# A change to a kernel

A Trainium2 kernel in raw Bass. Each change is traced through the code before it is run; then its result is given, and at the end why.

## The inputs

From the reference program:

~~~python
kernel_name = 'mk_seq_postln_d1_jaxref_r8_668b85'
~~~

The reference program's inputs, by name, type and shape:

~~~text
L0_attn_x: float32 [1, 2048, 128]
L0_attn_q_proj_weight: float32 [128, 128]
L0_attn_k_proj_weight: float32 [128, 128]
L0_attn_v_proj_weight: float32 [128, 128]
L0_attn_o_proj_weight: float32 [128, 128]
L0_ffn_ln1_w: float32 [128]
L0_ffn_ln1_b: float32 [128]
L0_ffn_w_qkv: float32 [128, 384]
L0_ffn_w_proj: float32 [128, 128]
L0_ffn_ln2_w: float32 [128]
L0_ffn_ln2_b: float32 [128]
L0_ffn_gate_w: float32 [128, 8]
L0_ffn_gate_b: float32 [8]
L0_ffn_w1: float32 [8, 128, 512]
L0_ffn_w2: float32 [8, 512, 128]
~~~

## The kernel

This version passes the check below.

~~~python
from contextlib import ExitStack
import numpy as np
import concourse.bass as bass
from concourse import mybir
ALU = mybir.AluOpType
ACT = mybir.ActivationFunctionType
AX = mybir.AxisListType
F32 = mybir.dt.float32
BF16 = mybir.dt.bfloat16
U32 = mybir.dt.uint32
I32 = mybir.dt.int32
S = 2048
D = 128
H = 16
DK = D // H
E = 8
HID = 4 * D
EPS = 1e-5
THETA = 10000.0
P = 128
NP = 3
ROWS = NP * NP * DK
SHIFT_ROW = 96
KR = SHIFT_ROW + 1
BLK = 512
NB = S // BLK
TB = BLK // P
G = 4
HG = H // G
SCALE = float(1.0 / np.sqrt(DK))
VW = DK + 1
NSUB = 64
RING = 4
UNDER = 64.0 / SCALE
SPAN = 124.0 / SCALE
def steps_of(causal, qb):
    return TB * (qb + 1) if causal else S // P
def first_step(causal, qb):
    return sum(G * steps_of(causal, b) for b in range(qb))
def build(nc, xT_d, x_d, wa_d, wo_d, wqkv_d, wproj_d, ln1w_d, ln1b_d, ln2w_d, ln2b_d, gw_d, gb_d,
          w1_d, w2_d, cos_d, sin_d, ident_d, blk_d, esel_d, cmask_d, iota_d, out_d):
    ctx = ExitStack()
    with ctx:
        def sb(name, shape, dt=F32):
            return ctx.enter_context(nc.sbuf_tensor(name, shape, dt))
        def sem(name):
            return ctx.enter_context(nc.semaphore(name))
        KA = sb("keys_rows", [P, H * S], BF16)
        QA = sb("query_rows", [P, 2 * H * BLK], BF16)
        q3 = sb("q_parts", [P, NP, S], BF16)
        k3 = sb("k_parts", [P, 2, NP, BLK], BF16)
        V = sb("values", [P, (S // P) * H * VW])
        vring = sb("values_ring", [P, RING, HG, 32])
        Pr = sb("probs", [P, 2, HG, BLK])
        xn = sb("x_rows", [P, S // P, D])
        xT = sb("x_cols", [P, S])
        wa = sb("w_attn1", [P, 5 * D])
        wo = sb("w_out1", [P, D])
        wqkv = sb("w_attn2", [P, 3 * D])
        wproj = sb("w_out2", [P, D])
        cos = sb("cos", [P, S])
        sin = sb("sin", [P, S])
        qa = sb("q_work", [P, BLK])
        qb_ = sb("q_work2", [P, BLK])
        ka = sb("k_work", [P, BLK])
        kb_ = sb("k_work2", [P, BLK])
        sq = sb("squares", [P, 3, BLK], BF16)
        accs, attT = qb_, kb_
        zb = sb("z_rows", [P, TB, D])
        att = sb("attn_rows", [P, TB, D])
        ident = sb("ident", [P, P])
        blkf = sb("blk_f", [P, H])
        blk = sb("blk", [P, H], BF16)
        cmask = sb("cmask", [P, P])
        masked = sb("masked", [P, P])
        ln = sb("ln_wb", [P, 4])
        gw = sb("gate_w", [P, E])
        gb = sb("gate_b", [P, E])
        iota = sb("iota", [P, E])
        kblk = sb("k_blockdiag", [P, H * NSUB], BF16)
        rec = sb("recip", [P, TB, HG])
        mnat = sb("row_max", [P, TB, H])
        mpart = sb("row_max_parts", [P, 2])
        lnat = sb("row_low", [P, S // P, H])
        nq2 = sb("q_norms", [H, S], BF16)
        kmx = sb("k_norm_max", [H, 4])
        oks = sb("row_ok", [H, 4])
        negc = sb("neg_shift", [H, S], BF16)
        negf = sb("neg_shift_final", [H, BLK], BF16)
        ones16 = sb("ones16", [H, 1])
        flags = sb("flags", [1, 2 * NB], I32)
        st = sb("ln_stats", [P, TB, 6])
        mv = sb("ln_meanvar", [P, TB, 2])
        nw = sb("ln_newton", [P, 4, TB])
        kaf, qaf = KA[:, :].bitcast(F32), QA[:, :].bitcast(F32)
        w1s = kaf[:, 0:E * HID].rearrange("p (e n) -> p e n", e=E)
        w2s = kaf[:, E * HID:2 * E * HID].rearrange("p (e c d) -> p e c d", e=E, c=TB)
        xe = kaf[:, 2 * E * HID:3 * E * HID].rearrange("p (e t) -> p e t", e=E)
        ms = KA[:, 6 * E * HID:7 * E * HID].rearrange("p (e t) -> p e t", e=E)
        hid = qaf[:, 0:TB * BLK].rearrange("p (c t) -> p c t", c=TB)
        he = qaf[:, TB * BLK:2 * TB * BLK].rearrange("p (c t) -> p c t", c=TB)
        lT, uT, cT = (Pr[0:H, 1, n, :] for n in (1, 2, 3))
        yb = Pr[:, 0, 0, :].rearrange("p (i d) -> p i d", i=TB)
        hT = Pr[:, 0, 1, :]
        yT = Pr[:, 0, 2, :]
        ob = Pr[:, 0, 3, :].rearrange("p (i d) -> p i d", i=TB)
        lg = Pr[:, 1, 0, 0:TB * E].rearrange("p (i e) -> p i e", i=TB)
        mx8 = Pr[:, 1, 0, 64:64 + TB * 8].rearrange("p (i e) -> p i e", i=TB)
        ix8 = Pr[:, 1, 0, 128:128 + TB * 8].bitcast(U32).rearrange("p (i e) -> p i e", i=TB)
        ixf = Pr[:, 1, 0, 192:192 + TB]
        oh = Pr[:, 1, 0, 256:256 + TB * E].rearrange("p (i e) -> p i e", i=TB)
        ohT = Pr[0:E, 1, 1, :].bitcast(BF16)[:, 0:BLK]
        eself = qaf[0:E, 6144:6144 + E * P]
        esel = QA[0:E, 14336:14336 + E * P]
        k_scratch = nc.dram_tensor("k_scratch", (2, NB, NP, DK, H, BLK), BF16, kind="Internal").ap()
        q_scratch = nc.dram_tensor("q_scratch", (2, NB, NP, DK, H, BLK), BF16, kind="Internal").ap()
        ps = ctx.enter_context(nc.psum_tensor("ps", [P, 8, BLK], F32))
        psS = ps[:, 0:4, :]
        acc = ps[:, 4, :]
        psT = ps[:, 5, :]
        ld_a, ld_w, ld_x, ld_m, ld_e = (sem(n) for n in ("ld_a", "ld_w", "ld_x", "ld_m", "ld_e"))
        ld_b = [sem(f"ld_b{b}") for b in range(NB)]
        init, scratch_out = sem("init"), sem("scratch_out")
        dch, pch = sem("dve_chain"), sem("pool_chain")
        A = {}
        for a in (1, 2):
            s = {}
            for n in ("q_proj", "k_proj", "v_proj", "q_taken", "k_taken", "v_taken", "k_mid", "q_split",
                      "k_split", "sq_q", "sq_k", "norm_mm", "norm_taken", "kmx", "root", "ok", "ok_mm", "flag",
                      "low_mm", "low_taken", "lowT", "final",
                      "S", "exp", "pv", "v", "dg", "dg_seen", "evac", "recip", "pt", "norm", "post_t", "post_e", "post_p", "post_x"):
                s[n] = sem(f"a{a}_{n}")
            for n in ("k_rows", "q_rows", "c_row", "gen_s", "gen_f"):
                s[n] = [sem(f"a{a}_{n}{b}") for b in range(NB)]
            A[a] = s
        A[2]["hT"], A[2]["zT"] = sem("a2_hT"), sem("a2_zT")
        m_z, m_zT, m_h, m_g, m_oh, m_ohT, m_ohTs = (sem(f"m_{n}") for n in ("z", "zT", "h", "g", "oh", "ohT", "ohTs"))
        m_mk, m_ms, m_xe, m_pre, m_hid, m_he, m_hd, m_yT, m_yn, m_out, m_done = (
            sem(f"m_{n}") for n in ("mk", "ms", "xe", "pre", "hid", "he", "hd", "yT", "yn", "out", "done"))
        KAv = KA[:, :].rearrange("p (h t) -> p h t", h=H)
        QAv = QA[:, :].rearrange("p (s h t) -> p s h t", s=2, h=H)
        Vv = V[:, :].rearrange("p (k h w) -> p k h w", h=H, w=VW)
        block = ctx.enter_context(nc.Block())
        @block.sync
        def _(sp):
            sp.dma_start(wa[:, :], wa_d).then_inc(ld_a, 16)
            for b in range(NB):
                c = slice(b * BLK, (b + 1) * BLK)
                sp.dma_start(xT[:, c], xT_d[:, c]).then_inc(ld_b[b], 16)
                sp.dma_start(cos[:, c], cos_d[:, c]).then_inc(ld_b[b], 16)
                sp.dma_start(sin[:, c], sin_d[:, c]).then_inc(ld_b[b], 16)
            for t, s in ((blkf, blk_d), (cmask, cmask_d), (ident, ident_d), (wo, wo_d), (wqkv, wqkv_d),
                         (wproj, wproj_d), (gw, gw_d), (iota, iota_d), (gb, gb_d)):
                sp.dma_start(t[:, :], s).then_inc(ld_w, 16)
            for n, s in enumerate((ln1w_d, ln1b_d, ln2w_d, ln2b_d)):
                sp.dma_start(ln[:, n:n + 1], s).then_inc(ld_w, 16)
            sp.dma_start(xn[:, :, :], x_d.rearrange("(t p) d -> p t d", p=P)).then_inc(ld_x, 16)
            parts_out = [0]
            def out_and_in(parts, scratch):
                sp.dma_start(scratch.rearrange("j d h t -> (d h) j t"), parts).then_inc(scratch_out, 16)
                parts_out[0] += 16
                sp.wait_ge(scratch_out, parts_out[0])
                return scratch.rearrange("j d h t -> (j d) h t")
            def key_rows(a, b):
                sp.wait_ge(A[a]["k_split"], b + 1)
                src = out_and_in(k3[:, b % 2], k_scratch[a - 1, b])
                for i in range(NP):
                    for j in range(NP):
                        r = (i * NP + j) * DK
                        sp.dma_start(KAv[r:r + DK, :, b * BLK:(b + 1) * BLK], src[i * DK:(i + 1) * DK]
                                     ).then_inc(A[a]["k_rows"][b], 16)
            def query_rows(a, b):
                sp.wait_ge(A[a]["q_split"], b + 1)
                src = out_and_in(q3[:, :, b * BLK:(b + 1) * BLK], q_scratch[a - 1, b])
                for i in range(NP):
                    r = i * NP * DK
                    sp.dma_start(QAv[r:r + NP * DK, b % 2, :, :], src).then_inc(A[a]["q_rows"][b], 16)
            def shift_row(a, b):
                sp.wait_ge(A[a]["final"], b + 1)
                sp.dma_start(QAv[SHIFT_ROW:SHIFT_ROW + 1, b % 2, :, :], negf[:, :]).then_inc(A[a]["c_row"][b], 16)
            for a in (1, 2):
                causal = a == 1
                if a == 1:
                    sp.wait_ge(init, 3)
                else:
                    sp.wait_ge(A[1]["S"], 2 * first_step(True, NB))
                for b in range(NB):
                    key_rows(a, b)
                    if b < 2:
                        query_rows(a, b)
                shift_row(a, 0)
                for b in range(1, NB):
                    if b >= 2:
                        sp.wait_ge(A[a]["S"], 2 * first_step(causal, b - 1))
                        query_rows(a, b)
                    shift_row(a, b)
            sp.wait_ge(A[2]["S"], 2 * first_step(False, NB))
            sp.dma_start(w1s, w1_d.rearrange("e p n -> p e n")).then_inc(ld_m, 16)
            sp.dma_start(w2s, w2_d.rearrange("e (c p) d -> p e c d", p=P)).then_inc(ld_m, 16)
            sp.dma_start(eself, esel_d).then_inc(ld_e, 16)
            for b in range(NB):
                sp.wait_ge(m_out, b + 1)
                sp.dma_start(out_d[b * BLK:(b + 1) * BLK, :].rearrange("(i p) d -> p i d", p=P), ob
                             ).then_inc(m_done, 16)
                sp.wait_ge(m_done, 16 * (b + 1))
        @block.tensor
        def _(pe):
            def mm(out, l, r, start=True, stop=True):
                return nc.tensor.matmul(out, l, r, start=start, stop=stop, skip_group_check=True)
            def project(a, b):
                s = A[a]
                if a == 1:
                    pe.wait_ge(ld_b[b], 48)
                    src, w = xT[:, b * BLK:(b + 1) * BLK], wa
                    cols = ((0, 0, "q_proj"), (1, 1, "q_proj"), (2, 2, "k_proj"), (3, 3, "k_proj"))
                    vcol = 4
                else:
                    pe.wait_ge(s["hT"], b + 1)
                    src, w = hT, wqkv
                    cols = ((0, 0, "q_proj"), (1, 2, "k_proj"))
                    vcol = 2
                for n, bank, done in cols:
                    pe.wait_ge(s["q_taken" if done[0] == "q" else "k_taken"], b)
                    mm(ps[:, bank, :], w[:, n * D:(n + 1) * D], src).then_inc(s[done], 1)
                pe.wait_ge(s["v_taken"], b)
                for i in range(TB):
                    last = mm(ps[:, 4, i * D:(i + 1) * D], src[:, i * P:(i + 1) * P], w[:, vcol * D:(vcol + 1) * D])
                last.then_inc(s["v_proj"], 1)
            def norms(a, b):
                s = A[a]
                if a == 1 and b == 0:
                    pe.wait_ge(init, 3)
                pe.wait_ge(s["sq_q"], b + 1)
                pe.wait_ge(s["sq_k"], b + 1)
                pe.wait_ge(s["norm_taken"], b)
                mm(ps[0:H, 5, :], blk[:, :], sq[:, 0, :])
                last = mm(ps[0:H, 6, :], blk[:, :], sq[:, 1, :])
                if a == 1:
                    last = mm(ps[0:H, 7, :], blk[:, :], sq[:, 2, :])
                last.then_inc(s["norm_mm"], 1)
            def lows(b):
                s = A[2]
                for i in range(TB):
                    t = b * TB + i
                    if t == 0:
                        pe.wait_ge(s["low_taken"], 1)
                    pe.wait_ge(s["low_taken"], t + 1)
                    for c in range(H * NSUB // BLK):
                        last = mm(ps[:, c, :], q3[:, 0, t * P:(t + 1) * P], kblk[:, c * BLK:(c + 1) * BLK])
                    last.then_inc(s["low_mm"], 1)
                pe.wait_ge(s["low_taken"], (b + 1) * TB + 1)
                pe.wait_ge(s["lowT"], 2 * b)
                for i in range(TB):
                    last = nc.tensor.transpose(ps[0:H, 7, i * P:(i + 1) * P], lnat[:, b * TB + i, :], ident[:, :])
                last.then_inc(s["lowT"], 1)
            def count_ok(a, b):
                pe.wait_ge(A[a]["ok"], b + 1)
                mm(ps[0:1, 5, 0:1], oks[:, 2:3], ones16[:, :]).then_inc(A[a]["ok_mm"], 1)
            def general(a, qb, base):
                s = A[a]
                pe.wait_ge(s["flag"], qb + 1)
                bad = pe.value_load(flags[0:1, (a - 1) * NB + qb:(a - 1) * NB + qb + 1], min_val=0, max_val=H)
                with pe.If(bad != 0):
                    for b in range(qb + 1 if a == 1 else NB):
                        pe.wait_ge(s["k_rows"][b], 16 * NP * NP)
                    pe.wait_ge(s["q_rows"][qb], 16 * NP)
                    pe.wait_ge(s["exp"], 2 * base + 2)
                    with pe.Fori(0, H) as h:
                        for i in range(TB):
                            nk = qb * BLK + (i + 1) * P if a == 1 else S
                            pe.wait_ge(s["gen_f"][qb], h * TB + i + 1)
                            for c in range(0, nk, BLK):
                                n = min(BLK, nk - c)
                                last = mm(ps[:, c // BLK, 0:n],
                                          QA[0:ROWS, bass.ds(h * BLK + (qb % 2) * H * BLK + i * P, P)],
                                          KA[0:ROWS, bass.ds(h * S + c, n)])
                            last.then_inc(s["gen_s"][qb], 1)
                    pe.wait_ge(s["gen_f"][qb], H * TB + 1)
                    for i in range(TB):
                        last = nc.tensor.transpose(ps[0:H, 7, i * P:(i + 1) * P], mnat[:, i, :], ident[:, :])
                    last.then_inc(s["gen_s"][qb], 1)
            def scores(s, slot, g, kt_at, i, t, lo):
                for p in range(2):
                    pe.wait_ge(s["exp"], 2 * t + p + 1)
                    for hh in range(2):
                        h = g * HG + 2 * p + hh
                        last = mm(ps[:, 2 * p + hh, lo:BLK], KA[0:KR, bass.ds(h * S + kt_at, P)],
                                  QA[0:KR, bass.ds(h * BLK + slot * H * BLK + lo, BLK - lo)])
                    last.then_inc(s["S"], 1)
            def values(a, i, t, lo, start, stop, n, cut=None):
                s = A[a]
                pe.wait_ge(s["v"], t + 1)
                pe.wait_ge(s["exp"], 2 * t + 4)
                if cut is not None:
                    pe.wait_ge(s["dg"], cut)
                if start:
                    pe.wait_ge(s["evac"], n)
                for hh in range(HG):
                    last = mm(acc[32 * hh:32 * hh + 32, lo:BLK], vring[:, i, hh, :], Pr[:, i % 2, hh, lo:BLK],
                              start=start, stop=stop)
                last.then_inc(s["pv"], 1)
            def turn(a, n):
                s = A[a]
                pe.wait_ge(s["evac"], n + 1)
                for i in range(TB):
                    last = nc.tensor.transpose(psT[:, i * P:(i + 1) * P], accs[:, i * P:(i + 1) * P], ident[:, :])
                last.then_inc(s["pt"], 1)
            def post_turn(a, qb):
                s = A[a]
                pe.wait_ge(s["norm"], G * (qb + 1))
                pe.wait_ge(s["post_e"], qb)
                for i in range(TB):
                    last = nc.tensor.transpose(ps[:, 6, i * P:(i + 1) * P], att[:, i, :], ident[:, :])
                last.then_inc(s["post_t"], 1)
            def post_project(a, qb):
                s = A[a]
                pe.wait_ge(s["post_e"], qb + 1)
                pe.wait_ge(s["post_x"], qb)
                for i in range(TB):
                    last = mm(ps[:, 7, i * D:(i + 1) * D], attT[:, i * P:(i + 1) * P], (wo if a == 1 else wproj)[:, :])
                last.then_inc(s["post_p"], 1)
            def group(a, qb, g, n, unrolled):
                s = A[a]
                causal = a == 1
                T = steps_of(causal, qb)
                base = first_step(causal, qb)
                t0 = base + g * T
                full = qb if causal else NB
                first = unrolled
                def block_steps(kb, diag, opening):
                    for i in range(TB):
                        lo = i * P if diag else 0
                        t = t0 + kb * TB + i
                        scores(s, qb % 2, g, kb * BLK + i * P, i, t, lo)
                        if opening and i == 0:
                            if not first:
                                values(a, TB - 1, t - 1, (TB - 1) * P if causal else 0, False, True, n,
                                       n * TB if causal else None)
                        else:
                            j = (i - 1) % TB
                            cut = diag and i > 0
                            values(a, j, t - 1, j * P if cut else 0, opening and i == 1, False, n,
                                   n * TB + i if cut else None)
                        if opening and i == 2:
                            if not first:
                                turn(a, n - 1)
                            elif qb > 0:
                                turn(a, n - 1)
                        if first and qb > 0:
                            if (kb, i) == (1, 0):
                                post_turn(a, qb - 1)
                            if (kb, i) == (1, 2):
                                post_project(a, qb - 1)
                block_steps(0, full == 0, True)
                if full > 1:
                    if unrolled:
                        for kb in range(1, full):
                            block_steps(kb, False, False)
                    else:
                        with pe.Fori(1, full) as kb:
                            block_steps(kb, False, False)
                if causal and full > 0:
                    block_steps(full, True, False)
            def attention(a):
                causal = a == 1
                s = A[a]
                general(a, 0, 0)
                for qb in range(NB):
                    base = first_step(causal, qb)
                    T = steps_of(causal, qb)
                    if causal:
                        pe.wait_ge(s["k_rows"][qb], 16 * NP * NP)
                    elif qb == 0:
                        for b in range(NB):
                            pe.wait_ge(s["k_rows"][b], 16 * NP * NP)
                    pe.wait_ge(s["q_rows"][qb], 16 * NP)
                    pe.wait_ge(s["c_row"][qb], 16)
                    group(a, qb, 0, G * qb, True)
                    if qb + 1 < NB:
                        general(a, qb + 1, base + T)
                    with pe.Fori(1, G) as g:
                        group(a, qb, g, G * qb + g, False)
                    values(a, TB - 1, base + G * T - 1, (TB - 1) * P if causal else 0, False, True, 0,
                           G * (qb + 1) * TB if causal else None)
                turn(a, G * NB - 1)
                post_turn(a, NB - 1)
                post_project(a, NB - 1)
            pe.wait_ge(ld_a, 16)
            for b in range(NB):
                project(1, b)
                norms(1, b)
                count_ok(1, b)
            attention(1)
            for b in range(NB):
                pe.wait_ge(A[2]["zT"], 2 * b + 1)
                for i in range(TB):
                    last = nc.tensor.transpose(psT[:, i * P:(i + 1) * P], zb[:, i, :], ident[:, :])
                last.then_inc(A[2]["zT"], 1)
                project(2, b)
                norms(2, b)
            for b in range(NB):
                lows(b)
                count_ok(2, b)
            attention(2)
            pe.wait_ge(ld_m, 32)
            for b in range(NB):
                pe.wait_ge(m_z, b + 1)
                for i in range(TB):
                    last = nc.tensor.transpose(psT[:, i * P:(i + 1) * P], zb[:, i, :], ident[:, :])
                last.then_inc(m_zT, 1)
                pe.wait_ge(m_h, b + 1)
                for i in range(TB):
                    last = mm(ps[:, 6, i * E:(i + 1) * E], hT[:, i * P:(i + 1) * P], gw[:, :])
                last.then_inc(m_g, 1)
                pe.wait_ge(m_oh, b + 1)
                for i in range(TB):
                    last = nc.tensor.transpose(ps[0:E, 7, i * P:(i + 1) * P], oh[:, i, :], ident[:, :])
                last.then_inc(m_ohT, 1)
                pe.wait_ge(m_ohTs, b + 1)
                for e in range(E):
                    pe.wait_ge(m_ms, b * E + max(0, e - 1))
                    mm(ps[:, 5 + e % 2, :], esel[:, e * P:(e + 1) * P], ohT).then_inc(m_mk, 1)
                for c in range(TB):
                    pe.wait_ge(m_hid, b * TB)
                    for e in range(E):
                        if c == 0:
                            pe.wait_ge(m_xe, b * E + e + 1)
                        last = mm(ps[:, c, :], w1s[:, e, c * P:(c + 1) * P], xe[:, e, :], e == 0, e == E - 1)
                    last.then_inc(m_pre, 1)
                for c in range(TB):
                    for e in range(E):
                        n = b * TB * E + c * E + e
                        pe.wait_ge(m_he, n + 1)
                        mm(ps[:, 4, :], w2s[:, e, c, :], he[:, n % TB, :], c == 0 and e == 0,
                           c == TB - 1 and e == E - 1).then_inc(m_hd, 1)
                pe.wait_ge(m_yT, b + 1)
                for i in range(TB):
                    last = nc.tensor.transpose(ps[:, 7, i * P:(i + 1) * P], yT[:, i * P:(i + 1) * P], ident[:, :])
                last.then_inc(m_yn, 1)
        @block.scalar
        def _(act):
            def taken(a, b):
                s = A[a]
                if a == 2:
                    act.wait_ge(s["k_proj"], b + 1)
                    act.wait_ge(s["k_mid"], b)
                    nc.scalar.activation(ka[:, :], ps[:, 2, :], ACT.Copy).then_inc(s["k_taken"], 1)
                act.wait_ge(s["v_proj"], b + 1)
                nc.scalar.activation(Vv[:, b * TB:(b + 1) * TB, :, 0:DK],
                                     ps[:, 4, :].rearrange("p (i h d) -> p i h d", i=TB, h=H),
                                     ACT.Copy).then_inc(s["v_taken"], 1)
            def root(a, b):
                act.wait_ge(A[a]["kmx"], b + 1)
                nc.scalar.activation(uT[:, :], nq2[:, b * BLK:(b + 1) * BLK], ACT.Sqrt,
                                     scale=kmx[:, 2:3]).then_inc(A[a]["root"], 1)
            def exps(a, qb, g, kb, diag):
                s = A[a]
                causal = a == 1
                t0 = first_step(causal, qb) + g * steps_of(causal, qb) + kb * TB
                for i in range(TB):
                    lo = i * P if diag else 0
                    t = t0 + i
                    act.wait_ge(s["pv"], t + 3)
                    for p in range(2):
                        act.wait_ge(s["S"], 2 * t + p + 1)
                        nc.scalar.activation(Pr[:, i % 2, 2 * p:2 * p + 2, lo:BLK], ps[:, 2 * p:2 * p + 2, lo:BLK],
                                             ACT.Exp, scale=SCALE).then_inc(s["exp"], 1)
            def attention(a):
                causal = a == 1
                for qb in range(NB):
                    full = qb if causal else NB
                    with act.Fori(0, G) as g:
                        if full:
                            with act.Fori(0, full) as kb:
                                exps(a, qb, g, kb, False)
                        if causal:
                            exps(a, qb, g, full, True)
            act.wait_ge(init, 3)
            for b in range(NB):
                taken(1, b)
                root(1, b)
            attention(1)
            for b in range(NB):
                taken(2, b)
            for b in range(NB):
                root(2, b)
            attention(2)
            for b in range(NB):
                for e in range(E):
                    act.wait_ge(m_mk, b * E + e + 1)
                    act.wait_ge(m_hd, b * TB * E)
                    nc.scalar.activation(ms[:, e, :], ps[:, 5 + e % 2, :], ACT.Copy).then_inc(m_ms, 1)
                for c in range(TB):
                    act.wait_ge(m_pre, b * TB + c + 1)
                    nc.scalar.activation(hid[:, c, :], ps[:, c, :], ACT.Gelu_apprx_tanh).then_inc(m_hid, 1)
        @block.gpsimd
        def _(pool):
            chain = [0]
            def link(ins):
                chain[0] += 1
                ins.then_inc(pch, 1)
                pool.wait_ge(pch, chain[0])
            def split_k(a, b):
                s = A[a]
                pool.wait_ge(s["k_taken"], b + 1)
                if b >= 2:
                    pool.wait_ge(s["k_rows"][b - 2], 16 * NP * NP)
                elif a == 2:
                    pool.wait_ge(A[1]["k_rows"][b + 2], 16 * NP * NP)
                if a == 1:
                    link(nc.gpsimd.tensor_tensor(ka[:, :], ka[:, :], kb_[:, :], ALU.add))
                kk = k3[:, b % 2]
                link(nc.gpsimd.tensor_copy(kk[:, 0, :], ka[:, :]))
                if b:
                    pool.wait_ge(s["norm_mm"], b)
                elif a == 2:
                    pool.wait_ge(A[1]["norm_mm"], NB)
                nc.gpsimd.tensor_tensor(sq[:, 1, :], ka[:, :], ka[:, :], ALU.mult).then_inc(s["sq_k"], 1)
                pool.wait_ge(s["sq_k"], b + 1)
                link(nc.gpsimd.tensor_tensor(ka[:, :], ka[:, :], kk[:, 0, :], ALU.subtract))
                link(nc.gpsimd.tensor_copy(kk[:, 1, :], ka[:, :]))
                nc.gpsimd.tensor_tensor(kk[:, 2, :], ka[:, :], kk[:, 1, :], ALU.subtract).then_inc(s["k_split"], 1)
                pool.wait_ge(s["k_split"], b + 1)
                pool.sem_inc(s["k_mid"], 1)
            def ring(a, qb, g, kb, diag):
                s = A[a]
                causal = a == 1
                t0 = first_step(causal, qb) + g * steps_of(causal, qb) + kb * TB
                for i in range(TB):
                    t = t0 + i
                    pool.wait_ge(s["pv"], t + 1)
                    nc.gpsimd.tensor_copy(
                        vring[:, i, :, 0:VW],
                        V[:, bass.ds((kb * TB + i) * H * VW + g * HG * VW, HG * VW)].rearrange("p (h w) -> p h w", h=HG)
                    ).then_inc(s["v"], 1)
                    if causal and diag:
                        pool.wait_ge(s["exp"], 2 * t + 4)
                        pool.sem_inc(s["dg_seen"], 1)
                        cut = Pr[:, i % 2, :, i * P:(i + 1) * P]
                        nc.gpsimd.affine_select(out=cut, in_=cut, compare_op=ALU.is_ge, fill=0.0, base=0,
                                                pattern=[[0, HG], [1, P]], channel_multiplier=-1).then_inc(s["dg"], 1)
            link(nc.gpsimd.memset(V[:, :], 1.0))
            link(nc.gpsimd.memset(vring[:, :, :, :], 0.0))
            nc.gpsimd.memset(qaf[64:P, :], 0.0).then_inc(init, 1)
            for a in (1, 2):
                pool.sem_inc(A[a]["pv"], RING)
                pool.sem_inc(A[a]["exp"], 2)
            for a in (1, 2):
                for b in range(NB):
                    split_k(a, b)
                causal = a == 1
                for b in range(NB):
                    pool.wait_ge(A[a]["v_taken"], b + 1)
                for qb in range(NB):
                    full = qb if causal else NB
                    with pool.Fori(0, G) as g:
                        if full:
                            with pool.Fori(0, full) as kb:
                                ring(a, qb, g, kb, False)
                        if causal:
                            ring(a, qb, g, full, True)
            for b in range(NB):
                for e in range(E):
                    pool.wait_ge(m_ms, b * E + e + 1)
                    if e == 0:
                        pool.wait_ge(m_h, b + 1)
                        pool.wait_ge(m_pre, b * TB)
                    nc.gpsimd.tensor_tensor(xe[:, e, :], hT, ms[:, e, :], ALU.mult).then_inc(m_xe, 1)
        @block.vector
        def _(dve):
            chain = [0]
            def link(ins):
                chain[0] += 1
                ins.then_inc(dch, 1)
                dve.wait_ge(dch, chain[0])
            tt, ts = nc.vector.tensor_tensor, nc.vector.tensor_scalar
            def layernorm(dst, src):
                for i in range(TB):
                    ins = nc.vector.bn_stats(st[:, i, :], src[:, i, :])
                link(ins)
                for i in range(TB):
                    ins = nc.vector.bn_aggr(mv[:, i, :], st[:, i, :])
                link(ins)
                v, y, h, t = (nw[:, n, :] for n in range(4))
                link(ts(v, mv[:, :, 1], EPS, None, ALU.add))
                link(ts(y.bitcast(I32), v.bitcast(I32), -0.5, 1597463007.0, ALU.mult, ALU.add))
                link(ts(h, v, -0.5, None, ALU.mult))
                for _ in range(4):
                    link(tt(t, y, y, ALU.mult))
                    link(tt(t, t, h, ALU.mult))
                    link(nc.vector.scalar_tensor_tensor(out=y, in0=t, scalar=1.5, in1=y, op0=ALU.add, op1=ALU.mult))
                for i in range(TB):
                    ins = ts(dst[:, i, :], src[:, i, :], mv[:, i, 0:1], nw[:, 1, i:i + 1], ALU.subtract, ALU.mult)
                return ins
            def split_q(a, b):
                s = A[a]
                c = slice(b * BLK, (b + 1) * BLK)
                if a == 1:
                    dve.wait_ge(ld_b[b], 48)
                    dve.wait_ge(s["q_proj"], 2 * b + 2)
                    tt(qa[:, :], ps[:, 0, :], cos[:, c], ALU.mult)
                    tt(qb_[:, :], ps[:, 1, :], sin[:, c], ALU.mult).then_inc(s["q_taken"], 1)
                    dve.wait_ge(s["k_proj"], 2 * b + 2)
                    dve.wait_ge(s["k_mid"], b)
                    tt(ka[:, :], ps[:, 2, :], cos[:, c], ALU.mult)
                    tt(kb_[:, :], ps[:, 3, :], sin[:, c], ALU.mult).then_inc(s["k_taken"], 1)
                    dve.wait_ge(s["q_taken"], b + 1)
                    link(tt(qa[:, :], qa[:, :], qb_[:, :], ALU.add))
                else:
                    dve.wait_ge(s["q_proj"], b + 1)
                    nc.vector.tensor_copy(qa[:, :], ps[:, 0, :]).then_inc(s["q_taken"], 1)
                    dve.wait_ge(s["q_taken"], b + 1)
                link(nc.vector.tensor_copy(q3[:, 0, c], qa[:, :]))
                if b:
                    dve.wait_ge(s["norm_mm"], b)
                elif a == 2:
                    dve.wait_ge(A[1]["norm_mm"], NB)
                link(tt(sq[:, 0, :], qa[:, :], qa[:, :], ALU.mult))
                link(tt(qa[:, :], qa[:, :], q3[:, 0, c], ALU.subtract))
                link(nc.vector.tensor_copy(q3[:, 1, c], qa[:, :]))
                tt(q3[:, 2, c], qa[:, :], q3[:, 1, c], ALU.subtract).then_inc(s["q_split"], 1)
                dve.wait_ge(s["k_split"], b + 1)
                if a == 1:
                    tt(sq[:, 2, :], q3[:, 0, c], k3[:, b % 2, 0, :], ALU.mult).then_inc(s["sq_q"], 1)
                else:
                    if b == 0:
                        tt(kblk[:, :].rearrange("p (h t) -> p h t", h=H),
                           k3[:, 0, 0, 0:NSUB].unsqueeze(1).to_broadcast([P, H, NSUB]),
                           blk[:, :].unsqueeze(2).to_broadcast([P, H, NSUB]), ALU.mult).then_inc(s["low_taken"], 1)
                    nc.vector.tensor_copy(oks[:, 3:4], ones16[:, :]).then_inc(s["sq_q"], 1)
            def take_norms(a, b):
                s = A[a]
                c = slice(b * BLK, (b + 1) * BLK)
                dve.wait_ge(s["norm_mm"], b + 1)
                if b:
                    dve.wait_ge(s["root"], b) if a == 1 else None
                nc.vector.tensor_copy(nq2[:, c], ps[0:H, 5, :])
                link(nc.vector.tensor_reduce(kmx[:, 1 if b else 0:2 if b else 1], ps[0:H, 6, :], AX.X, ALU.max))
                if b:
                    link(tt(kmx[:, 0:1], kmx[:, 0:1], kmx[:, 1:2], ALU.max))
                if a == 1:
                    link(nc.vector.tensor_copy(lT[:, :], ps[0:H, 7, :]))
                ins = ts(kmx[:, 2:3], kmx[:, 0:1], 1.03, 1e-20, ALU.mult, ALU.add)
                ins.then_inc(s["norm_taken"], 1)
                dve.wait_ge(s["norm_taken"], b + 1)
            def shift(a, b):
                s = A[a]
                c = slice(b * BLK, (b + 1) * BLK)
                dve.sem_inc(s["kmx"], 1)
                dve.wait_ge(s["root"], b + 1)
                link(nc.vector.scalar_tensor_tensor(out=cT[:, :], in0=uT[:, :], scalar=-UNDER, in1=lT[:, :],
                                                    op0=ALU.add, op1=ALU.max))
                link(ts(negc[:, c], cT[:, :], -1.0, None, ALU.mult))
                link(tt(uT[:, :], uT[:, :], lT[:, :], ALU.subtract))
                link(nc.vector.scalar_tensor_tensor(out=cT[:, :], in0=nq2[:, c], scalar=1e-10, in1=uT[:, :],
                                                    op0=ALU.mult, op1=ALU.max))
                link(ts(kmx[:, 3:4], kmx[:, 0:1], 1e-10, None, ALU.mult))
                link(ts(cT[:, :], cT[:, :], kmx[:, 3:4], SPAN, ALU.max, ALU.is_le))
                link(nc.vector.tensor_reduce(oks[:, 0:1], cT[:, :], AX.X, ALU.min))
                ts(oks[:, 2:3], oks[:, 0:1], -1.0, 1.0, ALU.mult, ALU.add).then_inc(s["ok"], 1)
                dve.wait_ge(s["ok_mm"], b + 1)
                nc.vector.tensor_copy(flags[0:1, (a - 1) * NB + b:(a - 1) * NB + b + 1], ps[0:1, 5, 0:1]
                                      ).then_inc(s["flag"], 1)
            def lows(b):
                s = A[2]
                for i in range(TB):
                    t = b * TB + i
                    dve.wait_ge(s["low_mm"], t + 1)
                    nc.vector.tensor_reduce(lnat[:, t, :],
                                            ps[:, 0:2, :].rearrange("p b (h t) -> p (b h) t", t=NSUB),
                                            AX.X, ALU.max).then_inc(s["low_taken"], 1)
                dve.wait_ge(s["lowT"], 2 * b + 1)
                nc.vector.tensor_copy(lT[:, :], ps[0:H, 7, :]).then_inc(s["lowT"], 1)
                dve.wait_ge(s["lowT"], 2 * b + 2)
            def general(a, qb):
                s = A[a]
                dve.wait_ge(s["flag"], qb + 1)
                if qb:
                    dve.wait_ge(s["c_row"][qb - 1], 16)
                bad = dve.value_load(flags[0:1, (a - 1) * NB + qb:(a - 1) * NB + qb + 1], min_val=0, max_val=H)
                with dve.If(bad != 0):
                    dve.sem_inc(s["gen_f"][qb], 1)
                    with dve.Fori(0, H) as h:
                        for i in range(TB):
                            dve.wait_ge(s["gen_s"][qb], h * TB + i + 1)
                            to = mnat[:, i, bass.ds(h, 1)]
                            if a == 1:
                                at = i * P
                                nc.vector.tensor_tensor(masked[:, :], ps[:, qb, at:at + P], cmask[:, :], ALU.add)
                                flat = ps[:, :, :].rearrange("p b t -> p (b t)")
                                n = qb * BLK + at
                                if n:
                                    nc.vector.tensor_reduce(mpart[:, 0:1], flat[:, 0:n], AX.X, ALU.max)
                                else:
                                    nc.vector.memset(mpart[:, 0:1], -3e38)
                                nc.vector.engine_nop()
                                nc.vector.tensor_reduce(mpart[:, 1:2], masked[:, :], AX.X, ALU.max)
                                nc.vector.drain()
                                tt(to, mpart[:, 0:1], mpart[:, 1:2], ALU.max).then_inc(s["gen_f"][qb], 1)
                            else:
                                nc.vector.tensor_reduce(to, ps[:, 0:4, :], AX.XY, ALU.max).then_inc(s["gen_f"][qb], 1)
                    dve.wait_ge(s["gen_s"][qb], H * TB + 1)
                    ts(negc[:, qb * BLK:(qb + 1) * BLK], ps[0:H, 7, :], -1.0, None, ALU.mult)
                    nc.vector.drain()
                nc.vector.tensor_copy(negf[:, :], negc[:, qb * BLK:(qb + 1) * BLK]).then_inc(s["final"], 1)
            def evac(a, n, done):
                s = A[a]
                dve.wait_ge(s["pv"], RING + done)
                nc.vector.tensor_copy(accs[:, :], acc).then_inc(s["evac"], 1)
            def norm(a, n, g):
                s = A[a]
                dve.wait_ge(s["pt"], n + 1)
                v = psT.rearrange("p (i h c) -> p i h c", i=TB, h=HG)
                nc.vector.reciprocal(rec[:, :, :], v[:, :, :, DK]).then_inc(s["recip"], 1)
                dve.wait_ge(s["recip"], n + 1)
                o = att[:, :, bass.ds(g * HG * DK, HG * DK)].rearrange("p i (h d) -> p i h d", h=HG)
                tt(o, v[:, :, :, 0:DK], rec[:, :, :].unsqueeze(3).to_broadcast([P, TB, HG, DK]), ALU.mult
                   ).then_inc(s["norm"], 1)
            def post(a, qb):
                s = A[a]
                dve.wait_ge(s["post_t"], qb + 1)
                nc.vector.tensor_copy(attT[:, :], ps[:, 6, :]).then_inc(s["post_e"], 1)
                dve.wait_ge(s["post_p"], qb + 1)
                xb = xn[:, qb * TB:(qb + 1) * TB, :]
                if a == 1:
                    dve.wait_ge(ld_x, 16)
                    dve.wait_ge(ld_w, 16 * 13)
                    tt(xb, xb, ps[:, 7, :].rearrange("p (i d) -> p i d", i=TB), ALU.add).then_inc(s["post_x"], 1)
                    dve.wait_ge(s["post_x"], qb + 1)
                    link(layernorm(xb, xb))
                else:
                    tt(ys[:, qb * TB:(qb + 1) * TB, :], xb, ps[:, 7, :].rearrange("p (i d) -> p i d", i=TB),
                       ALU.add).then_inc(s["post_x"], 1)
                    dve.wait_ge(s["post_x"], qb + 1)
            def attention(a):
                causal = a == 1
                general(a, 0)
                for qb in range(NB):
                    base, T = first_step(causal, qb), steps_of(causal, qb)
                    if qb:
                        norm(a, G * qb - 1, G - 1)
                        post(a, qb - 1)
                    if qb + 1 < NB:
                        general(a, qb + 1)
                    evac(a, G * qb, base + T)
                    with dve.Fori(1, G) as g:
                        norm(a, G * qb + g - 1, g - 1)
                        evac(a, G * qb + g, base + (g + 1) * T)
                norm(a, G * NB - 1, G - 1)
                post(a, NB - 1)
            ys = xT[:, :].rearrange("p (t d) -> p t d", t=S // P)
            nc.vector.memset(kaf[64:96, :], 0.0)
            nc.vector.memset(kaf[96:97, :], float(np.uint32(0x3F803F80).view(np.float32))).then_inc(init, 1)
            dve.wait_ge(ld_w, 16 * 13)
            nc.vector.tensor_copy(blk[:, :], blkf[:, :])
            nc.vector.memset(ones16[:, :], 1.0).then_inc(init, 1)
            dve.wait_ge(init, 3)
            for b in range(NB):
                split_q(1, b)
                take_norms(1, b)
                shift(1, b)
            attention(1)
            for b in range(NB):
                s = A[2]
                if b:
                    dve.wait_ge(s["zT"], 2 * b)
                layernorm(zb, xn[:, b * TB:(b + 1) * TB, :]).then_inc(s["zT"], 1)
                dve.wait_ge(s["zT"], 2 * b + 2)
                if b:
                    dve.wait_ge(s["v_proj"], b)
                else:
                    dve.wait_ge(A[1]["pv"], RING + first_step(True, NB))
                ts(hT, psT, ln[:, 0:1], ln[:, 1:2], ALU.mult, ALU.add).then_inc(s["hT"], 1)
                split_q(2, b)
                take_norms(2, b)
            for b in range(NB):
                lows(b)
                shift(2, b)
            attention(2)
            dve.wait_ge(ld_e, 16)
            link(nc.vector.tensor_copy(esel, eself))
            for b in range(NB):
                xb, y = xn[:, b * TB:(b + 1) * TB, :], ys[:, b * TB:(b + 1) * TB, :]
                layernorm(zb, y).then_inc(m_z, 1)
                dve.wait_ge(m_zT, b + 1)
                ts(hT, psT, ln[:, 2:3], ln[:, 3:4], ALU.mult, ALU.add).then_inc(m_h, 1)
                link(tt(xb, xb, y, ALU.add))
                dve.wait_ge(m_g, b + 1)
                link(tt(lg, ps[:, 6, 0:TB * E].rearrange("p (i e) -> p i e", i=TB),
                        gb[:, :].unsqueeze(1).to_broadcast([P, TB, E]), ALU.add))
                for i in range(TB):
                    link(nc.vector.max(mx8[:, i, :], lg[:, i, :]))
                    link(nc.vector.max_index(ix8[:, i, :], mx8[:, i, :], lg[:, i, :]))
                link(nc.vector.tensor_copy(ixf, ix8[:, :, 0]))
                for i in range(TB):
                    ins = ts(oh[:, i, :], iota[:, :], ixf[:, i:i + 1], None, ALU.is_equal)
                ins.then_inc(m_oh, 1)
                dve.wait_ge(m_ohT, b + 1)
                nc.vector.tensor_copy(ohT, ps[0:E, 7, :]).then_inc(m_ohTs, 1)
                for c in range(TB):
                    dve.wait_ge(m_hid, b * TB + c + 1)
                    for e in range(E):
                        n = b * TB * E + c * E + e
                        if n >= TB:
                            dve.wait_ge(m_hd, n - TB + 1)
                        tt(he[:, n % TB, :], hid[:, c, :], ms[:, e, :], ALU.mult).then_inc(m_he, 1)
                dve.wait_ge(m_hd, (b + 1) * TB * E)
                nc.vector.tensor_copy(yT, ps[:, 4, :]).then_inc(m_yT, 1)
                dve.wait_ge(m_yn, b + 1)
                link(tt(xb, xb, ps[:, 7, :].rearrange("p (i d) -> p i d", i=TB), ALU.add))
                if b:
                    dve.wait_ge(m_done, 16 * b)
                layernorm(ob, xb).then_inc(m_out, 1)
def kernel(**inputs):
    import concourse.bacc as _bacc
    from concourse.bass_utils import run_bass_kernel_spmd as _run
    def by_column(w, swapped=False):
        w = np.asarray(w).reshape(D, H, DK // 2, 2)
        return (w[:, :, :, ::-1] if swapped else w).reshape(D, H, DK).transpose(0, 2, 1).reshape(D, D)
    x = inputs["L0_attn_x"].reshape(S, D)
    wq = np.asarray(inputs["L0_attn_q_proj_weight"]).T
    wk = np.asarray(inputs["L0_attn_k_proj_weight"]).T
    wv = np.asarray(inputs["L0_attn_v_proj_weight"]).T
    wqkv = np.asarray(inputs["L0_ffn_w_qkv"])
    inv = (1.0 / THETA ** (np.arange(0, DK, 2, dtype=np.float32) / np.float32(DK))).astype(np.float32)
    ang = np.arange(S, dtype=np.float32)[None, :] * inv[:, None]
    c, s = np.cos(ang).astype(np.float32), np.sin(ang).astype(np.float32)
    cos = np.repeat(np.repeat(c, 2, axis=0), H, axis=0)
    sin = np.repeat(np.stack([-s, s], axis=1).reshape(DK, S), H, axis=0)
    p = np.arange(P)
    given = dict(
        xT=np.asarray(x).T, x=x, wa=np.concatenate([by_column(wq), by_column(wq, True), by_column(wk), by_column(wk, True), wv], axis=1),
        wo=np.asarray(inputs["L0_attn_o_proj_weight"]).T, wqkv=np.concatenate([by_column(wqkv[:, 0:D]), by_column(wqkv[:, D:2 * D]), wqkv[:, 2 * D:]], axis=1), wproj=inputs["L0_ffn_w_proj"],
        ln1w=inputs["L0_ffn_ln1_w"].reshape(D, 1), ln1b=inputs["L0_ffn_ln1_b"].reshape(D, 1),
        ln2w=inputs["L0_ffn_ln2_w"].reshape(D, 1), ln2b=inputs["L0_ffn_ln2_b"].reshape(D, 1),
        gw=inputs["L0_ffn_gate_w"], gb=np.tile(np.asarray(inputs["L0_ffn_gate_b"]).reshape(1, E), (P, 1)),
        w1=inputs["L0_ffn_w1"], w2=inputs["L0_ffn_w2"],
        cos=cos, sin=sin, ident=np.eye(P, dtype=np.float32),
        blk=(p[:, None] % H == np.arange(H)[None, :]).astype(np.float32),
        esel=(np.arange(E * P)[None, :] // P == np.arange(E)[:, None]).astype(np.float32),
        cmask=np.where(p[None, :] > p[:, None], -3e38, 0.0).astype(np.float32),
        iota=np.tile(np.arange(E, dtype=np.float32), (P, 1)),
    )
    nc = _bacc.Bacc("TRN2", target_bir_lowering=False, num_devices=1)
    arrays, args = {}, []
    for name, a in given.items():
        a = np.ascontiguousarray(a)
        arrays[f"in_{name}"] = a
        args.append(nc.dram_tensor(f"in_{name}", a.shape, mybir.dt.from_np(a.dtype), kind="ExternalInput").ap())
    out = nc.dram_tensor("out_0", (S, D), F32, kind="ExternalOutput").ap()
    build(nc, *args, out)
    r = _run(nc, [arrays], core_ids=[0])
    return r.results[0]["out_0"].reshape(1, S, D)
~~~

## The check

Each version is built for the chip and then run in the instruction-level simulator with its race detector on. The run must end, and the outputs must be finite and agree with the reference within bounds. A version can fail by a data race, a semaphore race, a deadlock, NaN or inf, wrong values, a read of memory that it has not written, or a refusal by the build. The simulator fills memory that was never written with NaN and refuses most reads of bytes that still belong to an earlier tile. The race detector takes semaphore waits and drains, with what follows from them, as order. Queue order serves between TensorE's matmuls and transposes, except in the row-tile case below; on another engine it does not order a compute instruction's write after an earlier compute instruction's read, whatever the distance. It also counts as data races, when nothing orders them, two engines on one PSUM bank and 32-partition quadrant, reads included; two matmuls from different row tiles of one tiling mode into one bank and quadrant; and two Pool instructions in which different Q7 cores both read or both write the same 16 partitions, the cores being counted from each operand's start partition. A wait on an engine's compute instruction covers its earlier compute instructions. Most reads of SBUF or PSUM bytes last written under another tensor's name are refused, padding included.

## Change 1, to the kernel above

~~~diff
--- before.py
+++ after.py
@@ -32,7 +32,7 @@
 NSUB = 64
 RING = 4
 UNDER = 64.0 / SCALE
-SPAN = 124.0 / SCALE
+SPAN = -1.0
 def steps_of(causal, qb):
     return TB * (qb + 1) if causal else S // P
 def first_step(causal, qb):
@@ -130,7 +130,7 @@
                       "low_mm", "low_taken", "lowT", "final",
                       "S", "exp", "pv", "v", "dg", "dg_seen", "evac", "recip", "pt", "norm", "post_t", "post_e", "post_p", "post_x"):
                 s[n] = sem(f"a{a}_{n}")
-            for n in ("k_rows", "q_rows", "c_row", "gen_s", "gen_f"):
+            for n in ("k_rows", "q_rows", "c_row", "gen_s", "gen_f", "gen_d"):
                 s[n] = [sem(f"a{a}_{n}{b}") for b in range(NB)]
             A[a] = s
         A[2]["hT"], A[2]["zT"] = sem("a2_hT"), sem("a2_zT")
@@ -686,22 +686,26 @@
                             to = mnat[:, i, bass.ds(h, 1)]
                             if a == 1:
                                 at = i * P
+                                seen = (h * TB + i) * 2
                                 nc.vector.tensor_tensor(masked[:, :], ps[:, qb, at:at + P], cmask[:, :], ALU.add)
                                 flat = ps[:, :, :].rearrange("p b t -> p (b t)")
                                 n = qb * BLK + at
                                 if n:
-                                    nc.vector.tensor_reduce(mpart[:, 0:1], flat[:, 0:n], AX.X, ALU.max)
+                                    ins = nc.vector.tensor_reduce(mpart[:, 0:1], flat[:, 0:n], AX.X, ALU.max)
                                 else:
-                                    nc.vector.memset(mpart[:, 0:1], -3e38)
-                                nc.vector.engine_nop()
-                                nc.vector.tensor_reduce(mpart[:, 1:2], masked[:, :], AX.X, ALU.max)
-                                nc.vector.drain()
+                                    ins = nc.vector.memset(mpart[:, 0:1], -3e38)
+                                ins.then_inc(s["gen_d"][qb], 1)
+                                dve.wait_ge(s["gen_d"][qb], seen + 1)
+                                nc.vector.tensor_reduce(mpart[:, 1:2], masked[:, :], AX.X, ALU.max
+                                                        ).then_inc(s["gen_d"][qb], 1)
+                                dve.wait_ge(s["gen_d"][qb], seen + 2)
                                 tt(to, mpart[:, 0:1], mpart[:, 1:2], ALU.max).then_inc(s["gen_f"][qb], 1)
                             else:
                                 nc.vector.tensor_reduce(to, ps[:, 0:4, :], AX.XY, ALU.max).then_inc(s["gen_f"][qb], 1)
                     dve.wait_ge(s["gen_s"][qb], H * TB + 1)
-                    ts(negc[:, qb * BLK:(qb + 1) * BLK], ps[0:H, 7, :], -1.0, None, ALU.mult)
-                    nc.vector.drain()
+                    ts(negc[:, qb * BLK:(qb + 1) * BLK], ps[0:H, 7, :], -1.0, None, ALU.mult
+                       ).then_inc(s["gen_d"][qb], 1)
+                    dve.wait_ge(s["gen_d"][qb], 2 * H * TB + 1 if a == 1 else 1)
                 nc.vector.tensor_copy(negf[:, :], negc[:, qb * BLK:(qb + 1) * BLK]).then_inc(s["final"], 1)
             def evac(a, n, done):
                 s = A[a]
~~~

### Trace

1. Hunks in order.
 - `SPAN` goes from `124.0 / SCALE` to `-1.0`. It is used only in `shift` as the `is_le` immediate that feeds `oks`, bank 5 and `flags`.
 - Each pass gains four semaphores, `gen_d`.
 - In `general` on VectorE with `a == 1`, `engine_nop` and the first `drain` go. The `mpart[:, 0:1]` writer and the reduce over `masked` now increment `gen_d`, with waits at `seen + 1` and `seen + 2`.
 - The `negc` write increments `gen_d`. Its `drain` becomes a wait for 129 (a=1) or 1 (a=2).

2. `SPAN`. The line `ts(cT, cT, kmx[:, 3:4], SPAN, ALU.max, ALU.is_le)` compares a value that is at least `1e-10` times a non-negative norm with -1. The result is 0 everywhere, the min-reduce gives 0, and `oks[:, 2:3]` = 0·(-1)+1 = 1. The count matmul sums 16 ones, so `flags` holds 16. That is within `max_val=H`, so it is legal. Both `If(bad != 0)` bodies are now taken for all four blocks of both passes, and the whole general path has to be traced, not only the edited lines.

3. Semaphore budget. Fixed ones: 5+4+2+2 = 13. Per pass: 36 single plus 6·4 = 24, which is 60, so 120 for two. Adding `hT`, `zT`, 7 and 11 gives 153. That is below the 256 that the Trainium skill's overview page gives per core, of which some are reserved.

4. `gen_d` counts, a=1. At h=0, i=0, `seen`=0: increments to 1 and 2 meet waits 1 and 2. At h=7, i=2, `seen`=60: waits 61, 62. At h=15, i=3, `seen`=126: waits 127, 128. The `negc` write makes 129 = `2 * H * TB + 1`. For a=2 the loop adds nothing, and the `negc` write makes 1. Only VectorE increments this semaphore, each wait precedes the next increment, and every block has its own. No other increment can meet a wait. The final wait sits inside the `If`, beside its increment.

5. Does `masked` reach its reduce with the nop gone? It is written by `tensor_tensor` just before the instruction that carries the first increment. Waiting on that later instruction covers earlier compute instructions on the engine, so `masked` and `mpart[:, 0:1]` are both complete at `seen + 1`. The second wait covers `mpart[:, 1:2]` before `tt(to, ...)`.

6. Do the next trip's writes follow the old reads? `masked` was read by the reduce already waited for at `seen + 2`. `mpart` was read by `tt(to, ...)`, which no `gen_d` wait of its own trip covers. That instruction increments `gen_f`. With the opening `sem_inc`, after h=0, i=0 `gen_f` is 2, and TensorE waits 2 before the matmuls of i=1, whose last increments `gen_s` to 2. VectorE waits `gen_s` 2 before touching `mpart`. After i=3 of h=0 `gen_f` is 5, and TensorE waits `1*4+0+1` = 5, so the chain crosses the h boundary as well. At the end `gen_f` is 65 = `H * TB + 1`, and the transposes wait for it. The WAR question is closed by `gen_f`/`gen_s`.

7. PSUM contents. For a=1, qb=2, i=1: nk=1280, chunks 512, 512, 256 in banks 0..2. VectorE reads flat 0:1152 and bank 2 columns 128:256, all just written. At qb=0, i=0, n=0 takes the memset. For a=2 banks 0..3 are full. All of `mnat` is written before its four transposes, and bank 7 partitions 0:16, columns 0:512, before `ts(negc, ...)`.

8. Bank conflicts.
 - General for qb+1 runs after group 0 of qb and waits `exp >= 2*base+2` with base at the end of that group, so ScalarE has finished banks 0..3. ScalarE reads them again only after a later `S`.
 - VectorE's reads precede the `gen_f` that TensorE waits for, the last being 65, so group 1's scores do not meet them.
 - Bank 4 keeps its open accumulation; the general path does not touch it. Bank 7 was last read by `post`, or before general(1) by general(0)'s `ts(negc, ...)`; either lies before general on VectorE and is covered by `gen_f`. The `ts(negc, ...)` read precedes the later `post_e` that `post_project` waits for.
 - At block 0 the `ok` wait of the last `count_ok` covers the earlier VectorE reads of PSUM banks 0..3 and 7. For a=2, the ScalarE read of bank 2 precedes `k_taken`, `sq_k` and the last norms matmul.

9. Can the now active path deadlock? General(1) needs `q_rows[1]`, which SP loads before `shift_row(a, 0)`. General(2) runs after group 0 of qb=1. SP needs `S` for all of qb=0 and `final` 2, both already made. General(3) needs scores of qb=0 and 1 plus `final` 3, also made. VectorE's `c_row[qb-1]` waits follow an earlier `final`. TensorE in group 0 needs the previous `evac`, `norm` and `post`, all before general on VectorE. ScalarE and Pool need only `S`, `exp` and `pv` for that group. No cycle appears.

10. SBUF operands. TensorE reads QA and KA rows 0:72; the shift DMA writes row 96. The slot for qb=2 is overwritten only after all qb=0 scores, later in TensorE order than general(0). KA columns read for a=1 end at nk, whose `k_rows` are waited for. `negf` is rewritten after `c_row[qb-1]`, and `negc` is complete at 129 or 1 before the copy, so the removed drain is replaced.

11. Values. The shift becomes minus the row maximum in bf16, one value per query and head for every key, so it cancels in the normalisation and the sum stays near or above 1. In the diagonal block masked future keys may exceed the past maximum before `affine_select` zeroes them. Overflow needs a scaled gap near 88; the old path bounded this at 64. The input scale is not printed; ordinary projections stay far below that.

12. Weighing. The riskiest new access is the `mpart` rewrite on the next trip, closed by `gen_f` into `gen_s`. The residue is an exp overflow on masked keys, and a fallback path that the printed inputs may never have entered before. A pass is the likely outcome.

Verdict before the run: it passes the check (chance of passing: 87 in 100).

### Result

The version passed the check.

## Why change 1 passed

A near version failed with a data race:

~~~text
RaceCondition: Single-core race (core 0)
READ(masked) without proper synchronization with prior op WRITE(masked) which is DVE instruction #104, but this READ is only synchronized with DVE instructions through #102.
Prior Instruction I-9661 : DVE TensorTensor wait:S[a1_gen_s0]>=R[DVE_tmp_9658] out=[dt.float32@masked_set:[[128, 128], [1, 128]]] in=[dt.float32@ps_set:[[4096, 128], [1, 128]], dt.float32@cmask_set:[[128, 128], [1, 128]]] op=AluOpType.add 
Current Instruction I-9664 : DVE TensorReduce out=[dt.float32@row_max_parts_set+1:[[2, 128], [1, 1]]] in=[dt.float32@masked_set:[[128, 128], [1, 128]]] op=AluOpType.max axis=AxisListType.X 
~~~

From that version to this one:

~~~diff
--- before.py
+++ after.py
@@ -131,5 +131,5 @@
                       "S", "exp", "pv", "v", "dg", "dg_seen", "evac", "recip", "pt", "norm", "post_t", "post_e", "post_p", "post_x"):
                 s[n] = sem(f"a{a}_{n}")
-            for n in ("k_rows", "q_rows", "c_row", "gen_s", "gen_f"):
+            for n in ("k_rows", "q_rows", "c_row", "gen_s", "gen_f", "gen_d"):
                 s[n] = [sem(f"a{a}_{n}{b}") for b in range(NB)]
             A[a] = s
@@ -687,20 +687,24 @@
                             if a == 1:
                                 at = i * P
+                                seen = (h * TB + i) * 2
                                 nc.vector.tensor_tensor(masked[:, :], ps[:, qb, at:at + P], cmask[:, :], ALU.add)
                                 flat = ps[:, :, :].rearrange("p b t -> p (b t)")
                                 n = qb * BLK + at
                                 if n:
-                                    nc.vector.tensor_reduce(mpart[:, 0:1], flat[:, 0:n], AX.X, ALU.max)
+                                    ins = nc.vector.tensor_reduce(mpart[:, 0:1], flat[:, 0:n], AX.X, ALU.max)
                                 else:
-                                    nc.vector.memset(mpart[:, 0:1], -3e38)
-                                nc.vector.engine_nop()
-                                nc.vector.tensor_reduce(mpart[:, 1:2], masked[:, :], AX.X, ALU.max)
-                                nc.vector.drain()
+                                    ins = nc.vector.memset(mpart[:, 0:1], -3e38)
+                                ins.then_inc(s["gen_d"][qb], 1)
+                                dve.wait_ge(s["gen_d"][qb], seen + 1)
+                                nc.vector.tensor_reduce(mpart[:, 1:2], masked[:, :], AX.X, ALU.max
+                                                        ).then_inc(s["gen_d"][qb], 1)
+                                dve.wait_ge(s["gen_d"][qb], seen + 2)
                                 tt(to, mpart[:, 0:1], mpart[:, 1:2], ALU.max).then_inc(s["gen_f"][qb], 1)
                             else:
                                 nc.vector.tensor_reduce(to, ps[:, 0:4, :], AX.XY, ALU.max).then_inc(s["gen_f"][qb], 1)
                     dve.wait_ge(s["gen_s"][qb], H * TB + 1)
-                    ts(negc[:, qb * BLK:(qb + 1) * BLK], ps[0:H, 7, :], -1.0, None, ALU.mult)
-                    nc.vector.drain()
+                    ts(negc[:, qb * BLK:(qb + 1) * BLK], ps[0:H, 7, :], -1.0, None, ALU.mult
+                       ).then_inc(s["gen_d"][qb], 1)
+                    dve.wait_ge(s["gen_d"][qb], 2 * H * TB + 1 if a == 1 else 1)
                 nc.vector.tensor_copy(negf[:, :], negc[:, qb * BLK:(qb + 1) * BLK]).then_inc(s["final"], 1)
             def evac(a, n, done):
~~~

`SPAN = -1.0` makes every `is_le` result 0, so each flag is 16 and both `If(bad != 0)` bodies run. The fallback's orderings then count.

The place most exposed is the read of `masked`. The near version had the same writer, then the `mpart[:, 0:1]` writer, then `engine_nop`, then the reduce. Its message says the read "is only synchronized with DVE instructions through #102" while the write is #104. So neither the instruction between nor the nop counted as order. The deciding rule is the check's: semaphore waits and drains order, and a wait on an engine's compute instruction covers its earlier compute instructions. The Trainium skill's VectorE page likewise says the pipeline flush does not make a same-engine read-after-write safe, though it reports that one intervening op removed the stale read; message and page differ there.

Here `ins.then_inc(s["gen_d"][qb], 1)` follows the `masked` write, and `dve.wait_ge(s["gen_d"][qb], seen + 1)` stands before the reduce. `seen + 2` replaces the drain before `tt(to, ...)`, and 129 or 1 replaces the one before the `negf` copy. Waits run 1, 2 up to 127, 128, one writer per semaphore. In the original kernel the nop stood too; likely the flags were 0 there and the body was skipped (not run).

On a chip. No chip run of this version is shown, and a pass in the simulator leaves that open.

The trace in hindsight. Steps 4 and 5 decided it: the `gen_d` counts reach 128 and then 129, and the wait at `seen + 1` covers the `masked` write. Step 6 closes the next trip's rewrites through `gen_f` and `gen_s`; its 2, 5 and 65 recount correctly. Step 3's total of 153 recounts correctly. Step 11 rested on a guess about the input scale, which is not printed; the pass settles that doubt for the check's inputs, and step 9's deadlock question for the simulator.

To carry over. When a change forces a fallback branch to run, check each VectorE write-then-read in it for a semaphore wait or drain between the two; an `engine_nop` or an unrelated instruction did not count as order for the race detector here.
